# A change to a kernel

A Trainium2 kernel in raw Bass. Each change is traced through the code before it is run; then its result is given, and at the end why.

## The inputs

From the reference program:

~~~python
kernel_name = 'mk_xattn_ffn_d1_seqx_r4_953d0d'
~~~

The reference program's inputs, by name, type and shape:

~~~text
x: float32 [16, 256, 256]
fside_BxSxS_0: float32 [16, 256, 256]
ctx_1024: float32 [16, 256, 256]
L0_xattn_Wq: float32 [256, 256]
L0_xattn_bq: float32 [256]
L0_xattn_Wk: float32 [256, 256]
L0_xattn_bk: float32 [256]
L0_xattn_Wv: float32 [256, 256]
L0_xattn_bv: float32 [256]
L0_xattn_Wp: float32 [256, 256]
L0_xattn_bp: float32 [256]
L0_ffn_w_router: float32 [256, 8]
L0_ffn_w_gating: float32 [256, 8]
L0_ffn_w_gate: float32 [8, 256, 1024]
L0_ffn_w_up: float32 [8, 256, 1024]
L0_ffn_w_down: float32 [8, 1024, 256]
~~~

## The kernel

This version passes the check below. Parts that the changes do not touch are left out, as marked.

~~~python
from contextlib import ExitStack
import concourse.bass as bass
from concourse import mybir
ALU = mybir.AluOpType
ACT = mybir.ActivationFunctionType
AX = mybir.AxisListType
F32 = mybir.dt.float32
F32R = mybir.dt.float32r
F16 = mybir.dt.float16
BF16 = mybir.dt.bfloat16
P = 128
SLOTS = 4
# ... lines 13 to 15 left out
def kernel_body(nc, x, ctx1, ctx2, Wq, bq, Wk, bk, Wv, bv, Wp, bp, w_router, w_gating,
                              w_gate, w_up, w_down, out):
    B, N, D = x.shape
    E, _, F = w_gate.shape
    HD = 16
    H = D // HD
    QT = N // P
    KC = 4
    NK = KC * P
    DC = D // P
    STEPS = H * QT
    AHEAD = 8
    QRING = 4
    BEHIND = 5
    RING = 8
    PAIRS = H // 2
    HS = SLOTS * HD
    VW = 3 * HD + 1
# ... lines 34 to 39 stand in the diff
    GB = 2
    PN = GB * N
    GROUPS = B // GB
    FC = 2
# ... lines 44 to 50 left out
    FTURNS = FSTEPS // STEPS
    START = GB * STEPS + 19
    CLOSED = START // STEPS + GB
# ... lines 54 to 61 left out
    with ExitStack() as ctx:
        def sem(name):
            return ctx.enter_context(nc.semaphore(name))
# ... lines 65 to 73 left out
        Pt = [sb(f"Pt{i}", [P, 2 * N]) for i in range(RING)]
# ... lines 75 to 77 left out
        ident_r = sb("ident_r", [P, P], F32R)
# ... lines 79 to 85 left out
        X = sb("X", [P, QT, D])
# ... lines 87 to 94 left out
        zT_hi, zT_lo = xT_hi, xT_lo
        cT_hi, cT_lo = sb("cT_hi", [P, DC, N], F32R), sb("cT_lo", [P, DC, N], F32R)
        QF = sb("QF", [P, QT, D])
        KVM = sb("KVM", [P, QT + KC, D])
# ... lines 99 to 104 stand in the diff
        KTs = sb("KTs", [P, PAIRS, NK], F32R)
        VS = sb("VS", [P, KC, H, VW], BF16)
        vres = sb("vres", [P, KC, 4 * HD])
        negmax = sb("negmax", [P, 2, 4])
        avs = sb("avs", [P, OCT, HD])
# ... lines 110 to 127 left out
        cwT = sb("cwT", [E, N])
# ... lines 129 to 135 left out
        W = [dict(g=(sb(f"wg_hi{n}", [P, DC, UF], F32R), sb(f"wg_lo{n}", [P, DC, UF], F32R)),
# ... lines 137 to 147 left out
        class Count:
            def __init__(self, name, per):
                self.sem, self.per = sem(name), per
# ... lines 151 to 158 left out
        x1t_in = [sem(f"x1t_in{k}") for k in range(GB)]; y_out = [sem(f"y_out{k}") for k in range(GB)]
        w_in = [sem(f"w_in{n}") for n in range(5)]; b_in = [sem(f"b_in{m}") for m in range(4)]; b_scaled = sem("b_scaled")
        ident_done = sem("ident_done"); const_ready = sem("const_ready")
        w_high = sem("w_high"); w_low = sem("w_low")
        x_in = Count("x_in", 16); c1_in = Count("c1_in", 16); c2_in = Count("c2_in", 16)
        xr_in = Count("xr_in", 16); xb_done = Count("xb_done", 1)
        x1_out = Count("x1_out", 16); cw_out = Count("cw_out", 16)
        st_done = Count("st_done", 2); mv_done = Count("mv_done", 5); ve_done = Count("ve_done", 1)
        rstd_done = Count("rstd_done", 1); xn_done = Count("xn_done", 2)
        xT_ps = Count("xT_ps", 1); xT_h = Count("xT_h", 1); xT_l = Count("xT_l", 1)
        cT_ps = Count("cT_ps", 1); cT_h = Count("cT_h", 1); cT_l = Count("cT_l", 1)
        q_ps = Count("q_ps", 1); q_done = Count("q_done", 1)
        kv_ps = Count("kv_ps", 2); kv_done = Count("kv_done", 2)
# ... lines 172 to 178 stand in the diff
        t_ps = Count("t_ps", 32); exp_done = Count("exp_done", 32)
        lo_dve = Count("lo_dve", STEPS // OCT * len(DVE_LOW)); lo_pool = Count("lo_pool", STEPS - lo_dve.per)
        av_ps = Count("av_ps", 32)
        avs_done = Count("avs_done", 4); rsum_done = Count("rsum_done", 4); att_done = Count("att_done", 4)
        aT_ps = Count("aT_ps", 1); aT_h = Count("aT_h", 1); aT_l = Count("aT_l", 1)
        o_ps = Count("o_ps", 1); x1_done = Count("x1_done", 1)
        st2_done = Count("st2_done", 2); mv2_done = Count("mv2_done", 5); ve2_done = Count("ve2_done", 1)
        rstd2_done = Count("rstd2_done", 1); x2_done = Count("x2_done", 2)
        x2T_ps = Count("x2T_ps", 1); x2T_h = Count("x2T_h", 1); x2T_l = Count("x2T_l", 1)
        lg_ps = Count("lg_ps", 1); lgs_done = Count("lgs_done", 1); lmax_done = Count("lmax_done", 1); ldif_done = Count("ldif_done", 1)
        lexp_done = Count("lexp_done", 2); lsum_done = Count("lsum_done", 1)
        cprod_done = Count("cprod_done", 1); csum_done = Count("csum_done", 2)
        cden_done = Count("cden_done", 1); crec_done = Count("crec_done", 1); cw_done = Count("cw_done", 1)
        cwT_ps = Count("cwT_ps", 1); cwT_done = Count("cwT_done", 1)
        CONSTS = 9
        LAST = (START + FSTEPS) // STEPS
        class Turn:
            def __init__(self, b):
                self.b = b
                self.closed = (b - CLOSED) // GB if b >= CLOSED and (b - CLOSED) % GB == 0 else None
                self.qs_at, self.ks_at, self.ms_at = (10, 8, 5) if b == -1 else (18, 12, 13)
            def has(self, d):
                return 0 <= self.b + d < B
            def wait(self, eng, count, d, nth):
                if (self.b + d) * count.per + nth > 0:
                    eng.wait_ge(count.sem, (self.b + d) * count.per + nth)
            def at(self, d):
                return bass.ds(self.b + d, 1)
            def f(self, step):
                f = self.b * STEPS + step - START
                return f if 0 <= f < FSTEPS else None
        def wait_for(eng, counter, nth):
            if nth > 0:
                eng.wait_ge(counter, nth)
        def turns(body):
            for b in range(-2, LAST + 1):
                body(Turn(b))
# ... lines 216 to 235 stand in the diff
        def items_of(b):
            present = [(s, name, k, d) for s, name, k, d in ITEMS if released(b, name, k, d)]
            if b == -1:
                present = [(FIRST_AT[name][k] if name in FIRST_AT else s, name, k, d) for s, name, k, d in present]
            return sorted(present)
        items, last_in = {}, {}
        for b in range(-2, LAST + 1):
            for step, name, k, d in items_of(b):
                joint = b * STEPS + step >= START
                one = joint or len(items) % 2 == 0
                items[b, step] = (name, k, d, one, last_in.get(one, []))
                last_in[one] = released(b, name, k, d)
                if not joint:
                    last_early = dict(last_in)
        def misc(turn, step):
            return items.get((turn.b, step), (None, None, None, None, None))
        def bank(one):
            return ps_m[:] if one else ps_o[:, 1, :]
        def wait_all(eng, freed):
            for counter, value in freed:
                eng.wait_ge(counter, value)
        def score_bank(j):
            return ps_s[0] if j - AHEAD >= START else ps_s[j % 2]
        def wait_scores_read(eng, j):
            wait_for(eng, max_done.sem, j if j - AHEAD >= START else j - 1)
        def key_bank(j):
            return ps_t[0] if j >= START else ps_t[j % 2]
        def wait_keys_read(eng, j):
            wait_for(eng, exp_done.sem, j if j >= START else j - 1)
# ... lines 265 to 274 left out
        def item_at(step, ahead):
            i = step + ahead
            return (i // STEPS, i % STEPS)
# ... lines 278 to 294 left out
        def slots(stack, t, a, b, step):
            return stack[:, t * H:(t + QT) * H, a:b:step, :]
        def heads_twice(flat):
            v = flat.rearrange("p t (h d) -> p (t h) d", d=HD)
            return v.unsqueeze(2).broadcast_to([P, QT * H, 2, HD])
        def heads(flat):
            return flat.rearrange("p t (h d) -> p (t h) d", d=HD)
# ... lines 302 to 306 left out
        def _(eng):
            def first_loads():
                def load_bias(m):
                    eng.dma_start(bias[:, m], (bq, bk, bv, bp)[m].rearrange("(o n) -> o n", o=1).broadcast_to([P, D])).then_inc(b_in[m], 16)
                for n, w in enumerate((Wk, Wv, Wq, Wp)):
# ... lines 312 to 314 left out
                    if n == 3:
                        eng.dma_start(VF[:, QT:KC, :], one(c2_v, Turn(-1), 1)).then_inc(c2_in.sem, 16)
# ... lines 317 to 323 left out
            def one(v, turn, d):
                return v[turn.at(d)].rearrange("o p t d -> p (o t) d")
            def body(turn):
                for step in range(STEPS):
                    if step == 0 and turn.has(-1):
                        turn.wait(eng, x1_out, -2, 16)
                        turn.wait(eng, x2_done, -2, QT)
                        eng.dma_start(X1[:], one(x_v, turn, -1)).then_inc(xr_in.sem, 16)
                    if step == 3 and turn.has(2):
                        turn.wait(eng, xn_done, 1, QT)
                        eng.dma_start(X[:], one(x_v, turn, 2)).then_inc(x_in.sem, 16)
                    if step == 5 and turn.has(2):
                        turn.wait(eng, cT_ps, 1, 1)
                        eng.dma_start(C1[:], one(c1_v, turn, 2)).then_inc(c1_in.sem, 16)
# ... lines 338 to 340 left out
                        load_weights((step - 6) // 8, 1)
                    if step == 8 and turn.has(1) and turn.b >= 0:
                        turn.wait(eng, v_3, 0, NOCT)
                        eng.dma_start(VF[:, QT:KC, :], one(c2_v, turn, 1)).then_inc(c2_in.sem, 16)
                    if step == 10 and turn.has(-1):
                        turn.wait(eng, x1_done, -1, 1)
                        eng.dma_start(x1_v[:, bass.ds((turn.b - 1) * QT, QT), :], X1[:]).then_inc(x1_out.sem, 16)
                    if step == 24 and turn.has(-1):
                        turn.wait(eng, cwT_done, -1, 1)
                        eng.dma_start(d_cw[:, bass.ds((turn.b - 1) * N, N)], cwT[:]).then_inc(cw_out.sem, 16)
                    f = turn.f(step)
                    if f is not None:
                        weights_ahead(f)
# ... lines 354 to 361 stand in the diff
            def load_weights(n, unit):
                e, quarter = unit // UPE % E, unit % UPE
                ff = slice(quarter * UF, (quarter + 1) * UF)
                w = (w_gate, w_up, w_down)[n][bass.ds(e, 1)]
# ... lines 366 to 384 left out
            def load_combine(expert):
                g, e = expert // E, expert % E
                if e == 0:
                    eng.wait_ge(cw_out.sem, 16 * GB * (g + 1))
# ... lines 389 to 391 left out
            def load_residual(g, k):
                batch = g * GB + k
                eng.wait_ge(x1_out.sem, 16 * (batch + 1))
                wait_for(eng, y_out[k], 16 * g)
                eng.dma_start(yt[k][:].rearrange("p (t n) -> p t n", n=D),
                              x1_v[:, bass.ds(batch * QT, QT), :]).then_inc(x1t_in[k], 16)
# ... lines 398 to 400 left out
            for count in (x1_out, cw_out):
                eng.wait_ge(count.sem, count.per * B)
        @block.tensor
        def _(pe):
# ... lines 405 to 407 left out
            def project(ps, col, width, a, t, w):
                n, last = 0, 3 * DC - 1
                for act, wt in passes(a, w):
                    for c in range(DC):
                        mm = pe.matmul(ps[:, col:col + width], act[:, c, t * P:(t + 1) * P], wt[:, c, :],
                                       start=(n == 0), stop=(n == last))
                        n += 1
                return mm
            def transpose_in(ps, src):
                for c in range(DC):
                    for t in range(QT):
                        mm = pe.transpose(ps[:, c * N + t * P:c * N + (t + 1) * P],
                                          src[:, t, c * P:(c + 1) * P], ident[:])
# ... lines 421 to 426 stand in the diff
                if name == "xT":
                    turn.wait(pe, xn_done, 1, QT)
                    transpose_in(ps, XN).then_inc(xT_ps.sem, 1)
                elif name == "cT":
# ... lines 431 to 433 left out
                    transpose_in(ps, C1).then_inc(cT_ps.sem, 1)
                elif name == "q":
                    turn.wait(pe, xT_h, 1, 1)
                    turn.wait(pe, xT_l, 1, 1)
                    if turn.b == -1:
                        pe.wait_ge(w_low, 3)
                    for t in range(QT):
                        mm = project(ps, t * D, D, (xT_hi, xT_lo), t, (wq_hi, wq_lo))
                    mm.then_inc(q_ps.sem, 1)
                elif name == "kv":
                    turn.wait(pe, cT_h, 1, 1)
                    turn.wait(pe, cT_l, 1, 1)
                    if turn.b == -1:
                        pe.wait_ge(w_low, 2)
                    project(ps, 0, 2 * D, (cT_hi, cT_lo), k, (wkv_hi, wkv_lo)).then_inc(kv_ps.sem, 1)
                elif name == "kT":
# ... lines 450 to 452 left out
                    if k == 0:
                        for count in (ks_h, ks_l, ms_h, ms_l):
                            turn.wait(pe, count, 1, 1)
                    for t in range(KC):
# ... lines 457 to 462 stand in the diff
                        for t in range(QT):
                            mm = pe.matmul(ps[:, t * P:(t + 1) * P], mq[k % 2][:, t, :], ident_b[:], start=True, stop=True)
                        mm.then_inc(qm_ps.sem, 1)
                    pair, da = q_ahead(k, d)
                    if turn.has(da):
                        if pair == 0:
                            turn.wait(pe, qs_h, da, 1)
                            turn.wait(pe, qs_l, da, 1)
                        for t in range(QT):
                            mm = pe.transpose(ps[:, N + t * P:N + (t + 1) * P].bitcast(F32R),
                                              stack_block(qstack, t, pair), ident_r[:])
                        mm.then_inc(qT_ps.sem, 1)
                elif name == "aT":
                    turn.wait(pe, att_done, -1, NOCT)
                    transpose_in(ps, ATT).then_inc(aT_ps.sem, 1)
                elif name == "o":
                    turn.wait(pe, aT_h, -1, 1)
                    turn.wait(pe, aT_l, -1, 1)
                    if turn.b == 1:
                        pe.wait_ge(w_low, 5)
                    for t in range(QT):
                        mm = project(ps, t * D, D, (zT_hi, zT_lo), t, (wp_hi, wp_lo))
                    mm.then_inc(o_ps.sem, 1)
                elif name == "y":
                    g = turn.closed
                    pe.wait_ge(acc_done, ADDS * (g + 1))
                    for t in range(QT):
                        for c in range(DC):
                            mm = pe.transpose(ps[:, t * D + c * P:t * D + (c + 1) * P], acc[:, c, k, t * P:(t + 1) * P], ident[:])
                    mm.then_inc(y_ps, 1)
                elif name == "x2T":
                    turn.wait(pe, x2_done, -1, QT)
                    transpose_in(ps, X2).then_inc(x2T_ps.sem, 1)
                elif name == "lg":
# ... lines 497 to 499 left out
                    for t in range(QT):
# ... lines 501 to 504 left out
                        for c in range(DC):
                            mm = pe.matmul(ps[:, col:col + 2 * E], x2_lo[:, c, t * P:(t + 1) * P], wr[:, c, 0, :],
                                           start=False, stop=(c == DC - 1))
                    mm.then_inc(lg_ps.sem, 1)
                elif name == "cwT":
                    turn.wait(pe, cw_done, -1, 1)
                    for t in range(QT):
                        mm = pe.transpose(ps[0:E, t * P:(t + 1) * P], cw[:, t, :], ident[:])
                    mm.then_inc(cwT_ps.sem, 1)
            def times_tokens(ps, f, w):
                n, g, q = 0, f // GROUP, f % FC
                for tok, wt in passes((xh[g % 2], xl[g % 2]), w):
                    for c in range(DC):
                        mm = pe.matmul(ps[:], wt[:, c, q * P:(q + 1) * P], tok[:, c].rearrange("p k n -> p (k n)"),
# ... lines 519 to 521 left out
            def gate(f):
# ... lines 523 to 525 left out
                if f % GROUP == 0:
                    for count in (x2T_h, x2T_l):
                        pe.wait_ge(count.sem, GB * (f // GROUP + 1))
# ... lines 529 to 536 left out
            def down(f):
# ... lines 538 to 541 left out
                for c in range(DC):
                    if at == 0:
                        wait_for(pe, wout_done, DC * (f // EXPERT - 1) + c + 1)
                    for n, (hid, wt) in enumerate(passes((h_hi[q], h_lo[q]), W[unit % 2]["d"])):
                        mm = pe.matmul(ps_o[:, c, :], wt[:, q, c * P:(c + 1) * P], hid[:],
                                       start=(at == 0 and n == 0), stop=(at == EXPERT - 1 and n == 2))
                    mm.then_inc(d_ps, 1)
            def before_ffn():
                pe.wait_ge(max_done.sem, START + AHEAD)
                pe.wait_ge(exp_done.sem, START)
                for count in (avs_done, rsum_done):
                    pe.wait_ge(count.sem, LAST_EARLY + 1)
# ... lines 554 to 556 left out
            def body(turn):
                for step in range(STEPS):
# ... lines 559 to 567 left out
                    for i in range(first, first + 4) if turn.has(d) and first % 4 == 0 else ():
# ... lines 569 to 573 left out
                        if i % OCT == 0:
                            turn.wait(pe, v_3, d, o + 1)
                            for count in (avs_done, rsum_done):
                                wait_for(pe, count.sem, octet_before(octet) + 1)
                        a = octet_bank(octet)[:, (i % OCT) * VW:(i % OCT + 1) * VW]
                        for kc in range(KC):
                            slot = (i // 4 * KC + kc) % RING
                            col = (h % 2) * N + qt * P
                            hi = Pt[slot][:].bitcast(BF16)
                            pe.matmul(a, hi[:, 2 * col + 1:2 * (col + P):2], VS[:, kc, h, :],
                                      start=(kc == 0), stop=False)
# ... lines 585 to 595 stand in the diff
                        pe.matmul(score_bank(j)[:], QTs[:, h // 2 % QRING, h % 2, qt * P:(qt + 1) * P],
                                  KTs[:, h // 2, :], start=True, stop=True).then_inc(s_ps.sem, 1)
                    if turn.has(0):
                        i = step
                        pair, kc = i // KC, i % KC
                        if kc == 0:
                            turn.wait(pe, qm_done, 0, 2 * pair + 2)
                        j = turn.b * STEPS + i
                        wait_keys_read(pe, j)
# ... lines 605 to 613 stand in the diff
            def tanh_of(f):
                act.wait_ge(g_ps, f + 1)
                wait_for(act, hl_done, f)
                act.activation(hf[:], ps_g[:], ACT.Tanh, scale=0.5).then_inc(tanh_done, 1)
            def high_of(f):
                act.wait_ge(hf_done, f + 1)
                act.activation(h_hi[f % FC][:], hf[:], ACT.Copy).then_inc(hh_done, 1)
            def weights_high(n, unit):
# ... lines 622 to 624 left out
                act.activation(W[unit % 2]["gud"[n]][0][:], raw_weights(n), ACT.Copy).then_inc(wh_done, 1)
            def weights_ahead(f):
# ... lines 627 to 629 left out
                elif f // FC + 2 < UNITS:
# ... lines 631 to 635 left out
            parts = [(wkv_hi[:, :, 0:D], wraw[:, 0]), (wkv_hi[:, :, D:2 * D], wraw[:, 1]), (wq_hi[:], wraw[:, 2]),
                     (wp_hi[:], wraw[:, 3]), (wr[:, :, 0, :], rraw[:])]
            act.wait_ge(ident_done, 2)
            act.activation(ident_r[:], ident[:], ACT.Copy).then_inc(ident_done, 1)
            act.activation(ident_b[:], ident[:], ACT.Copy).then_inc(ident_done, 1)
# ... lines 641 to 651 stand in the diff
                        before_ffn()
                    if f is not None:
                        if f + 1 < FSTEPS:
                            tanh_of(f + 1)
# ... lines 656 to 662 left out
                    if step == turn.qs_at and turn.has(1):
                        turn.wait(act, q_done, 1, 1)
                        turn.wait(act, qT_ps, 0, PAIRS)
                        act.activation(slots(qstack, 0, 0, 2, 1), heads_twice(QF[:]), ACT.Copy).then_inc(qs_h.sem, 1)
# ... lines 667 to 678 stand in the diff
                                turn.wait(act, kv_done, d, QT)
                                turn.wait(act, c2_in, d, 16)
                            turn.wait(act, av_ps, d - 1, OCT * (o + 1))
                            act.activation(v_part(o, 0), v_source(o), ACT.Copy).then_inc(v_1.sem, 1)
                        if step == at + 2 and turn.has(d):
                            turn.wait(act, v_r, d, o + 1)
                            act.activation(v_part(o, 1), v_rest(), ACT.Copy).then_inc(v_2.sem, 1)
                    if step == 18 and turn.has(-1):
                        turn.wait(act, ldif_done, -1, 1)
                        turn.wait(act, cprod_done, -2, 1)
                        turn.wait(act, lsum_done, -2, 1)
# ... lines 690 to 702 stand in the diff
                        d, full, hi, out_c, used = {
                            "xT": (1, xT_ps, xT_hi, xT_h, (q_ps, 1)),
                            "cT": (1, cT_ps, cT_hi, cT_h, (kv_ps, QT)),
                            "aT": (-1, aT_ps, zT_hi, aT_h, (o_ps, 1)),
# ... lines 707 to 709 left out
                        if name == "x2T":
                            wait_for(act, u_ps, GROUP * ((turn.b - 1) // GB - 1))
                        if name == "aT" and turn.has(0):
                            turn.wait(act, q_ps, 0, 1)
                        if name == "xT" and turn.has(-1):
                            turn.wait(act, o_ps, -1, 1)
                        act.activation(hi[:], ps[:].rearrange("p (c n) -> p c n", n=N), ACT.Copy).then_inc(out_c.sem, 1)
# ... lines 717 to 723 stand in the diff
                            act.wait_ge(const_ready, CONSTS)
                        if turn.has(da):
                            turn.wait(act, qT_ps, da, pair + 1)
                        if turn.has(d):
                            turn.wait(act, qm_ps, d, k + 1)
                            for h in range(2):
                                top = slice(HS * h + 2 * HD, HS * h + 2 * HD + 3)
                                act.activation(QTs[top, k % QRING, h, :], ps[top, 0:N], ACT.Copy).then_inc(qm_done.sem, 1)
                        if turn.has(da):
                            turn.wait(act, t_ps, da, KC * (pair - QRING + 1))
                            for h in range(2):
                                r = slice(HS * h, HS * h + HS)
                                act.activation(QTs[r, pair % QRING, h, :], ps[r, N:2 * N], ACT.Copy).then_inc(qT_done.sem, 1)
                    if name == "cwT":
# ... lines 738 to 743 stand in the diff
            parts = [(wkv_hi[:, :, 0:D], wkv_lo[:, :, 0:D], wraw[:, 0]), (wkv_hi[:, :, D:2 * D], wkv_lo[:, :, D:2 * D], wraw[:, 1]),
                     (wq_hi[:], wq_lo[:], wraw[:, 2]), (wp_hi[:], wp_lo[:], wraw[:, 3]), (wr[:, :, 0, :], wr[:, :, 1, :], rraw[:])]
            def split_low(n):
                hi, lo, raw = parts[n]
                dve.wait_ge(w_high, n + 1)
                dve.tensor_tensor(lo, raw, hi.bitcast(F32), ALU.subtract).then_inc(w_low, 1)
# ... lines 750 to 757 left out
            def low_of(f):
                dve.wait_ge(hh_done, f + 1)
                dve.tensor_tensor(h_lo[f % FC][:], hf[:], h_hi[f % FC][:].bitcast(F32), ALU.subtract).then_inc(hl_done, 1)
            def weigh_output(f, c):
# ... lines 762 to 766 left out
                if e == 0:
                    wait_for(dve, y_ps, GB * g)
                    part = acc[:, c].rearrange("p k n -> p (k n)")
                else:
                    wait_for(dve, acc_done, ADDS * g + DC * (e - 2) + c + 1)
                    part = wout[:, c, :]
# ... lines 773 to 778 left out
            def norm_stats(turn, d, at, step, src, src_in, stt, m, v, st_c, mv_c, ve_c, rs_c):
                if step == at:
                    turn.wait(dve, src_in, d, src_in.per)
                    turn.wait(dve, rs_c, d - 1, 1)
                    for t in range(QT):
                        dve.bn_stats(stt[:, t, :], src[:, t, :]).then_inc(st_c.sem, 1)
                if step == at + 1:
                    turn.wait(dve, st_c, d, QT)
                    dve.tensor_tensor(m[:, :, 2:4], stt[:, :, 1:3], stt[:, :, 4:6], ALU.add).then_inc(mv_c.sem, 1)
                    dve.tensor_tensor(m[:, :, 1], stt[:, :, 1], stt[:, :, 4], ALU.subtract).then_inc(mv_c.sem, 1)
# ... lines 789 to 797 left out
            def router_weights(turn, step):
                if not turn.has(-1):
                    return
                if step == 19:
                    turn.wait(dve, lexp_done, -1, 2)
                    dve.tensor_reduce(lsum[:], lexp[:], AX.X, ALU.add).then_inc(lsum_done.sem, 1)
                    dve.tensor_tensor(cprod[:], lexp[:, :, 0, :], lexp[:, :, 1, :],
                                      ALU.mult).then_inc(cprod_done.sem, 1)
                if step == 20:
# ... lines 807 to 810 left out
                    dve.tensor_reduce(csum[:], cprod[:], AX.X, ALU.add).then_inc(csum_done.sem, 1)
# ... lines 812 to 821 left out
            def normalise(turn, d, src, m, r, dst, done):
                for t in range(QT):
                    dve.tensor_scalar(dst[:, t, :], src[:, t, :], m[:, t, 0:1], r[:, t:t + 1],
                                      ALU.subtract, ALU.mult).then_inc(done.sem, 1)
            def body(turn):
                for step in range(STEPS):
# ... lines 828 to 843 left out
                    if turn.has(d) and i % OCT == OCT - 1:
                        o = i // OCT
                        a = octet_bank((turn.b + d) * NOCT + o)[:, 0:OCT * VW].rearrange("p (i w) -> p i w", w=VW)
                        turn.wait(dve, av_ps, d, i + 1)
                        turn.wait(dve, att_done, d, o)
                        dve.tensor_reduce(avs[:], a[:, :, 0:3 * HD].rearrange("p i (s d) -> p i d s", d=HD),
                                          AX.X, ALU.add).then_inc(avs_done.sem, 1)
                        dve.reciprocal(rsum[:], a[:, :, 3 * HD]).then_inc(rsum_done.sem, 1)
                    d, i = item_at(step, -BEHIND)
                    if turn.has(d) and i % OCT == OCT - 1:
# ... lines 854 to 858 left out
                        dve.tensor_tensor(
                            ATT[:, :, o * 4 * HD:(o + 1) * 4 * HD].rearrange("p t (h d) -> p h t d", d=HD),
                            avs[:].rearrange("p (h t) d -> p h t d", t=QT),
                            rsum[:].rearrange("p (h t) -> p h t", t=QT).unsqueeze(3).broadcast_to([P, OCT // QT, QT, HD]),
                            ALU.mult).then_inc(att_done.sem, 1)
                    if f is not None and f % EXPERT == EXPERT - 1:
                        weigh_output(f, 0)
                    if f is not None and f + 1 < FSTEPS:
                        low_of(f + 1)
# ... lines 868 to 886 stand in the diff
                        d, hi, lo, hi_c, lo_c, used = {
                            "xT": (1, xT_hi, xT_lo, xT_h, xT_l, (q_ps, 1)),
                            "cT": (1, cT_hi, cT_lo, cT_h, cT_l, (kv_ps, QT)),
                            "aT": (-1, zT_hi, zT_lo, aT_h, aT_l, (o_ps, 1)),
# ... lines 891 to 893 left out
                        dve.tensor_tensor(lo[:], ps[:].rearrange("p (c n) -> p c n", n=N), hi[:].bitcast(F32),
                                          ALU.subtract).then_inc(lo_c.sem, 1)
                    if name == "y":
                        dve.wait_ge(y_ps, turn.closed * GB + k + 1)
                        dve.wait_ge(x1t_in[k], 16 * (turn.closed + 1))
                        dve.tensor_tensor(yt[k][:], ps[:], yt[k][:], ALU.add).then_inc(y_done, 1)
                    if name == "kv":
                        turn.wait(dve, kv_ps, 1, k + 1)
                        if k == 0:
                            turn.wait(dve, ks_l, 0, 1)
# ... lines 904 to 907 left out
                        dve.tensor_tensor(KVM[:, k:k + QT + 1:QT, :], ps[:].rearrange("p (s n) -> p s n", n=D), bias[:, 1:3, :],
                                          ALU.add).then_inc(kv_done.sem, 1)
# ... lines 910 to 925 left out
                    if name == "lg":
                        parts = ps[:, 0:QT * 4 * E].rearrange("p (t s e) -> p t s e", t=QT, s=2)
                        lg = lgs[:].rearrange("p t (g e) -> p t g e", g=2)
                        turn.wait(dve, lg_ps, -1, 1)
                        dve.tensor_reduce(lgs[:], parts.rearrange("p t s e -> p t e s"), AX.X, ALU.add).then_inc(lgs_done.sem, 1)
                        turn.wait(dve, lgs_done, -1, 1)
                        dve.tensor_reduce(lmax[:], lg, AX.X, ALU.max).then_inc(lmax_done.sem, 1)
                        turn.wait(dve, lmax_done, -1, 1)
                        turn.wait(dve, lexp_done, -2, 2)
                        dve.tensor_tensor(ldif[:], lg, lmax[:].unsqueeze(3).broadcast_to([P, QT, 2, E]),
                                          ALU.subtract).then_inc(ldif_done.sem, 1)
                    if step == 29 and turn.has(2):
# ... lines 938 to 943 stand in the diff
            pool.memset(ident[:], 0.0).then_inc(ident_done, 1)
            pool.wait_ge(ident_done, 1)
            pool.affine_select(out=ident[:], in_=ident[:], compare_op=ALU.not_equal, fill=1.0, base=0,
                               pattern=[[-1, P]], channel_multiplier=1).then_inc(ident_done, 1)
            pool.memset(neg_half[:], -0.5).then_inc(const_ready, 1)
            pool.memset(zeros[:], 0.0).then_inc(const_ready, 1)
            pool.memset(kstack[:, :, 2, 3:HD].bitcast(F32), 0.0).then_inc(const_ready, 1)
            pool.memset(kstack[:, :, 2, 0:3].bitcast(F32), 1.0).then_inc(const_ready, 1)
            pool.memset(qstack[:, :, 2, :].bitcast(F32), 0.0).then_inc(const_ready, 1)
            pool.memset(VS[:, :, :, 3 * HD:VW], 1.0).then_inc(const_ready, 1)
            for m in mq:
                pool.memset(m[:], 0.0).then_inc(const_ready, 1)
            def take_off(turn, d, o, s, src, part_done, res, res_done):
                turn.wait(pool, part_done, d, o + 1)
                pool.tensor_tensor(res, src, v_part(o, s), ALU.subtract).then_inc(res_done.sem, 1)
            def weights_low(n, unit):
                hi, lo = W[unit % 2]["gud"[n]]
                pool.wait_ge(wh_done, 3 * unit + n + 1)
                pool.tensor_tensor(lo[:], raw_weights(n), hi[:].bitcast(F32), ALU.subtract).then_inc(wl_done, 1)
# ... lines 963 to 969 left out
            def add_output(f):
                expert = f // EXPERT
                g, e = expert // E, expert % E
                for c in range(DC):
                    part = acc[:, c].rearrange("p k n -> p (k n)")
                    pool.wait_ge(wout_done, DC * expert + c + 1)
                    wait_for(pool, acc_done, ADDS * g + DC * (e - 2) + c + 1)
                    pool.tensor_tensor(part, part, wout[:, c, :], ALU.add).then_inc(acc_done, 1)
            pool.wait_ge(const_ready, 2)
            def body(turn):
                for step in range(STEPS):
                    d, i = item_at(step, AHEAD - 1)
                    if turn.has(d) and i % 4 == 3:
                        pair = i // 4
# ... lines 984 to 987 left out
                        turn.wait(pool, max_done, d, i + 1)
                        turn.wait(pool, qm_ps, d, pair - 1)
# ... lines 990 to 993 left out
                        turn.wait(pool, mq_h, d, pair + 1)
                        pool.tensor_tensor(cols[:, :, :, 2 * HD + 1], nm, cols[:, :, :, 2 * HD],
                                           ALU.subtract).then_inc(mq_m.sem, 1)
                        pool.tensor_tensor(rest, nm, cols[:, :, :, 2 * HD], ALU.subtract).then_inc(mq_m.sem, 1)
                        turn.wait(pool, mq_m, d, 2 * pair + 2)
                        pool.tensor_tensor(cols[:, :, :, 2 * HD + 2], rest, cols[:, :, :, 2 * HD + 1],
                                           ALU.subtract).then_inc(mq_l.sem, 1)
# ... lines 1001 to 1014 left out
                    if turn.has(d) and not by_dve(i):
                        turn.wait(pool, exp_done, d, i + 1)
                        slot = i % RING
                        pool.tensor_tensor(Pt_lo[slot][:], Pt[slot][:], Pt[slot][:].bitcast(BF16)[:, 1::2],
                                           ALU.subtract).then_inc(lo_pool.sem, 1)
# ... lines 1020 to 1024 left out
                            take_off(turn, d, o, 1, v_rest(), v_2, v_part(o, 2), v_3)
                    if step == turn.qs_at and turn.has(1):
                        turn.wait(pool, qs_h, 1, 1)
                        pool.tensor_tensor(slots(qstack, 0, 3, 4, 1)[:, :, 0, :], heads(QF[:]),
                                           slots(qstack, 0, 0, 1, 1)[:, :, 0, :].bitcast(F32),
# ... lines 1030 to 1043 stand in the diff
                    if f is not None:
                        weights_ahead(f)
                        if f % EXPERT == EXPERT - 1 and f // EXPERT % E > 0:
                            add_output(f)
            turns(body)
# ... lines 1049 to 1070 left out
~~~

## The check

Each version is built for the chip and then run in the instruction-level simulator with its race detector on. The run must end, and the outputs must be finite and agree with the reference within bounds. A version can fail by a data race, a semaphore race, a deadlock, NaN or inf, wrong values, a read of memory that it has not written, or a refusal by the build. The simulator fills memory that was never written with NaN and refuses most reads of bytes that still belong to an earlier tile.

## Change 1, to the kernel above

~~~diff
--- before.py
+++ after.py
@@ -34,6 +34,8 @@
     OCT = 8
     NOCT = STEPS // OCT
     DVE_LOW = (1, 3, 5, 7)
+    QUADS = PAIRS // 2
+    FIRST_QUAD = 3
     SCALE = float(HD) ** -0.5
     T = B * N
     assert (N, D, H, B) == (256, 256, 16, 16) and F == 1024 and E == 8
@@ -99,6 +101,7 @@
         KF, VF = KVM[:, 0:QT, :], KVM[:, QT:QT + KC, :]
         qstack = sb("qstack", [P, QT * H, SLOTS, HD], F32R)
         kstack = sb("kstack", [P, KC * H, SLOTS, HD], F32R)
+        qkeys = kstack[:].rearrange("p a s d -> p (a s d)")[:, 0:KC * H * 2 * HD].rearrange("p (a s d) -> p a s d", s=2, d=HD)
         QTs = sb("QTs", [P, QRING, 2, N], F32R)
         mq = [sb(f"mq{i}", [P, QT, P], BF16) for i in range(2)]
         mrest = sb("mrest", [P, 4])
@@ -172,7 +175,7 @@
         qs_h = Count("qs_h", 1); qs_l = Count("qs_l", 1)
         ks_h = Count("ks_h", 1); ks_l = Count("ks_l", 1); ms_h = Count("ms_h", 1); ms_l = Count("ms_l", 1)
         qT_ps = Count("qT_ps", 8); qT_done = Count("qT_done", 16)
-        kT_ps = Count("kT_ps", 8); kT_done = Count("kT_done", 8)
+        kT_ps = Count("kT_ps", 8); kT_done = sem("kT_done"); ones_done = sem("ones_done")
         v_1 = Count("v_1", 4); v_r = Count("v_r", 4); v_2 = Count("v_2", 4); v_3 = Count("v_3", 4)
         s_ps = Count("s_ps", 32); max_done = Count("max_done", 32)
         mq_h = Count("mq_h", 8); mq_m = Count("mq_m", 16); mq_l = Count("mq_l", 8); qm_ps = Count("qm_ps", 8); qm_done = Count("qm_done", 16)
@@ -216,20 +219,30 @@
         ITEMS = [(0, "kT", 5, 0), (1, "kT", 6, 0), (2, "qq", 1, 0), (3, "cT", 0, 1), (4, "kT", 7, 0), (5, "aT", 0, -1),
                  (6, "qq", 2, 0), (8, "o", 0, -1), (9, "kv", 0, 1), (10, "qq", 3, 0), (11, "kv", 1, 1), (13, "xT", 0, 1),
                  (14, "qq", 4, 0), (15, "x2T", 0, -1), (16, "q", 0, 1), (17, "lg", 0, -1), (18, "qq", 5, 0), (19, "kT", 0, 1),
-                 (20, "kT", 1, 1), (21, "y", 0, 0), (22, "qq", 6, 0), (23, "cwT", 0, -1), (24, "y", 1, 0), (25, "kT", 2, 1),
-                 (26, "qq", 7, 0), (27, "kT", 3, 1), (28, "kT", 4, 1), (30, "qq", 0, 1)]
+                 (20, "kT", 1, 1), (21, "y", 0, 0), (22, "qq", 6, 0), (23, "cwT", 0, -1), (25, "kT", 2, 1),
+                 (26, "qq", 7, 0), (27, "kT", 3, 1), (28, "kT", 4, 1), (29, "y", 1, 0), (30, "qq", 0, 1),
+                 (0, "kQ", 3, 0), (19, "kQ", 0, 1), (24, "kQ", 1, 1), (27, "kQ", 2, 1)]
         FIRST_AT = {"cT": (1,), "xT": (2,), "kv": (4, 6), "q": (9,)}
         def q_ahead(k, d):
             return (k + 2) % PAIRS, d + (k + 2) // PAIRS
+        def by_quad(b):
+            return b >= FIRST_QUAD
+        def keys_done(b, pairs):
+            late = max(b - FIRST_QUAD, 0)
+            return (b - late) * PAIRS + late * 2 * QT * PAIRS + pairs * (2 * QT if by_quad(b) else 1)
         def released(b, name, k, d):
             turn = Turn(b)
+            if name in ("kT", "kQ"):
+                if not turn.has(d) or by_quad(b + d) != (name == "kQ"):
+                    return []
+                return [(kT_done, keys_done(b + d, 2 * k + 2 if name == "kQ" else k + 1))]
             if name == "y":
                 return [] if turn.closed is None else [(y_done, turn.closed * GB + k + 1)]
             if name == "qq":
                 ahead, da = q_ahead(k, d)
                 freed = [(d, qm_done, 2 * k + 2), (da, qT_done, 2 * ahead + 2)]
                 return [(count.sem, (b + at) * count.per + nth) for at, count, nth in freed if turn.has(at)]
-            count, nth = {"kT": (kT_done, k + 1), "kv": (kv_done, k + 1), "xT": (xT_l, 1), "cT": (cT_l, 1), "aT": (aT_l, 1),
+            count, nth = {"kv": (kv_done, k + 1), "xT": (xT_l, 1), "cT": (cT_l, 1), "aT": (aT_l, 1),
                           "x2T": (x2T_l, 1), "q": (q_done, 1), "o": (x1_done, 1), "lg": (ldif_done, 1),
                           "cwT": (cwT_done, 1)}[name]
             return [(count.sem, (b + d) * count.per + nth)] if turn.has(d) else []
@@ -354,8 +367,8 @@
                         combine_ahead(f)
                     if step in (10, 12) and turn.closed is not None:
                         load_residual(turn.closed, (step - 10) // 2)
-                    if step in (24, 26) and turn.closed is not None:
-                        batch = turn.closed * GB + (step - 24) // 2
+                    if step in (24, 30) and turn.closed is not None:
+                        batch = turn.closed * GB + (step - 24) // 6
                         eng.wait_ge(y_done, batch + 1)
                         eng.dma_start(out_v[:, bass.ds(batch * QT, QT), :],
                                       yt[batch % GB][:].rearrange("p (t n) -> p t n", n=D)).then_inc(y_out[batch % GB], 16)
@@ -421,6 +434,8 @@
                 return mm
             def stack_block(stack, t, pair):
                 return stack[:, t * H + 2 * pair:t * H + 2 * pair + 2].rearrange("p h s d -> p (h s d)")
+            def quad_block(t, quad):
+                return qkeys[:, t * H + 4 * quad:t * H + 4 * quad + 4].rearrange("p h s d -> p (h s d)")
             def do_misc(turn, name, k, d, one, freed):
                 ps = bank(one)
                 wait_all(pe, freed)
@@ -457,6 +472,13 @@
                         mm = pe.transpose(ps[:, t * P:(t + 1) * P].bitcast(F32R), stack_block(kstack, t, k),
                                           ident_r[:])
                     mm.then_inc(kT_ps.sem, 1)
+                elif name == "kQ":
+                    if k == 0:
+                        for count in (ks_h, ks_l, ms_h, ms_l):
+                            turn.wait(pe, count, 1, 1)
+                    for t in range(KC):
+                        mm = pe.transpose(ps[:, t * P:(t + 1) * P].bitcast(F32R), quad_block(t, k), ident_r[:])
+                    mm.then_inc(kT_ps.sem, 2)
                 elif name == "qq":
                     if turn.has(d):
                         turn.wait(pe, mq_l, d, k + 1)
@@ -585,11 +607,16 @@
                             mm = pe.matmul(a, Pt_lo[slot][:, col:col + P], VS[:, kc, h, :],
                                            start=False, stop=(kc == KC - 1))
                         mm.then_inc(av_ps.sem, 1)
+                    name, k, d, one, freed = misc(turn, step)
+                    if name:
+                        do_misc(turn, name, k, d, one, freed)
                     d, i = item_at(step, AHEAD)
                     if turn.has(d):
                         h, qt = i // QT, i % QT
                         if i % 4 == 0:
-                            turn.wait(pe, kT_done, d, h // 2 + 1)
+                            pe.wait_ge(kT_done, keys_done(turn.b + d, h // 2 + 1))
+                            if by_quad(turn.b + d):
+                                pe.wait_ge(ones_done, 2 * ((turn.b + d - FIRST_QUAD) * PAIRS + h // 2 + 1))
                             turn.wait(pe, qT_done, d, 2 * (h // 2) + 2)
                         j = (turn.b + d) * STEPS + i
                         wait_scores_read(pe, j)
@@ -605,9 +632,6 @@
                         pe.matmul(key_bank(j)[:], KTs[:, pair, kc * P:(kc + 1) * P],
                                   QTs[:, pair % QRING].rearrange("p h n -> p (h n)"),
                                   start=True, stop=True).then_inc(t_ps.sem, 1)
-                    name, k, d, one, freed = misc(turn, step)
-                    if name:
-                        do_misc(turn, name, k, d, one, freed)
             turns(body)
         @block.scalar
         def _(act):
@@ -641,11 +665,20 @@
             act.wait_ge(const_ready, 2)
             act.activation(QTs[:].rearrange("p r h n -> p (r h n)"), zeros[:, 0, 0:1].broadcast_to([P, QRING * 2 * N]),
                            ACT.Copy).then_inc(const_ready, 1)
+            def keys_out(turn, ps, pair, d):
+                turn.wait(act, t_ps, d - 1, 4 * pair + 4)
+                for h in range(2):
+                    for part in range(2):
+                        src = 2 * HD * (pair % 2 * 2 + h)
+                        dst = HS * h + 2 * HD * part
+                        act.activation(KTs[dst:dst + 2 * HD, pair, :], ps[src:src + 2 * HD, :], ACT.Copy).then_inc(kT_done, 1)
             def split_high(n):
                 hi, raw = parts[n]
                 act.wait_ge(w_in[n], 32 if n == 4 else 16)
                 act.activation(hi, raw, ACT.Copy).then_inc(w_high, 1)
+            keys_next = None
             def body(turn):
+                nonlocal keys_next
                 for step in range(STEPS):
                     f = turn.f(step)
                     if f == 0:
@@ -667,12 +700,19 @@
                     if step == turn.ks_at and turn.has(1):
                         turn.wait(act, kv_done, 1, QT)
                         turn.wait(act, kT_ps, 0, PAIRS)
-                        act.activation(slots(kstack, 0, 0, 4, 3), heads_twice(KF), ACT.Copy).then_inc(ks_h.sem, 1)
+                        if by_quad(turn.b + 1):
+                            act.activation(qkeys[:, 0:QT * H, 1, :], heads(KF), ACT.Copy).then_inc(ks_h.sem, 1)
+                        else:
+                            act.activation(slots(kstack, 0, 0, 4, 3), heads_twice(KF), ACT.Copy).then_inc(ks_h.sem, 1)
                     if step == turn.ms_at and turn.has(1):
                         turn.wait(act, c2_in, 1, 16)
                         turn.wait(act, kT_ps, 0, PAIRS)
-                        act.activation(slots(kstack, QT, 0, 4, 3), heads_twice(VF[:, QT:KC, :]),
-                                       ACT.Copy).then_inc(ms_h.sem, 1)
+                        if by_quad(turn.b + 1):
+                            act.activation(qkeys[:, QT * H:KC * H, 1, :], heads(VF[:, QT:KC, :]),
+                                           ACT.Copy).then_inc(ms_h.sem, 1)
+                        else:
+                            act.activation(slots(kstack, QT, 0, 4, 3), heads_twice(VF[:, QT:KC, :]),
+                                           ACT.Copy).then_inc(ms_h.sem, 1)
                     for o, at, d in v_at(turn):
                         if step == at and turn.has(d):
                             if o == 0:
@@ -690,13 +730,6 @@
                         for g, scale in enumerate((1.0, GATE_SCALE)):
                             act.activation(lexp[:, :, g, :], ldif[:, :, g, :], ACT.Exp,
                                            scale=scale).then_inc(lexp_done.sem, 1)
-                    if turn.has(0):
-                        i = step
-                        turn.wait(act, t_ps, 0, i + 1)
-                        turn.wait(act, av_ps, 0, KC * (i // KC) - RING + KC)
-                        if turn.b == 0 and i == 0:
-                            act.wait_ge(w_low, len(parts))
-                        act.activation(Pt[i % RING][:], key_bank(turn.b * STEPS + i)[:], ACT.Exp).then_inc(exp_done.sem, 1)
                     name, k, d, one, _ = misc(turn, step)
                     ps = bank(one) if name else None
                     if name in ("xT", "cT", "aT", "x2T"):
@@ -717,7 +750,13 @@
                     if name == "kT":
                         turn.wait(act, kT_ps, d, k + 1)
                         turn.wait(act, t_ps, d - 1, 4 * k + 4)
-                        act.activation(KTs[:, k, :], ps[:], ACT.Copy).then_inc(kT_done.sem, 1)
+                        act.activation(KTs[:, k, :], ps[:], ACT.Copy).then_inc(kT_done, 1)
+                    if name == "kQ":
+                        turn.wait(act, kT_ps, d, 2 * k + 2)
+                        keys_out(turn, ps, 2 * k, d)
+                    if keys_next:
+                        keys_out(turn, bank(keys_next[3]), 2 * keys_next[1] + 1, keys_next[2])
+                    keys_next = items[turn.b, step] if name == "kQ" else None
                     if name == "qq":
                         pair, da = q_ahead(k, d)
                         if turn.b == -1:
@@ -738,6 +777,13 @@
                         turn.wait(act, cwT_ps, -1, 1)
                         turn.wait(act, cw_out, -2, 16)
                         act.activation(cwT[:], ps[0:E, 0:N], ACT.Copy).then_inc(cwT_done.sem, 1)
+                    if turn.has(0):
+                        i = step
+                        turn.wait(act, t_ps, 0, i + 1)
+                        turn.wait(act, av_ps, 0, KC * (i // KC) - RING + KC)
+                        if turn.b == 0 and i == 0:
+                            act.wait_ge(w_low, len(parts))
+                        act.activation(Pt[i % RING][:], key_bank(turn.b * STEPS + i)[:], ACT.Exp).then_inc(exp_done.sem, 1)
             turns(body)
         @block.vector
         def _(dve):
@@ -868,19 +914,20 @@
                     if f is not None and f % EXPERT == EXPERT - 1:
                         weigh_output(f, 1)
                     router_weights(turn, step)
+                    for later in range(1, 3):
+                        name, k, d, _, _ = misc(turn, step - later)
+                        if name == "kQ":
+                            pair = 2 * k + later - 1
+                            dve.wait_ge(kT_done, keys_done(turn.b + d, pair + 1))
+                            for h in range(2):
+                                ones = slice(HS * h + 2 * HD, HS * h + 2 * HD + 3)
+                                dve.memset(KTs[ones, pair, :].bitcast(F32), 1.0).then_inc(ones_done, 1)
                     d, i = item_at(step, -1)
                     if turn.has(d) and by_dve(i):
                         turn.wait(dve, exp_done, d, i + 1)
                         slot = i % RING
                         dve.tensor_tensor(Pt_lo[slot][:], Pt[slot][:], Pt[slot][:].bitcast(BF16)[:, 1::2],
                                           ALU.subtract).then_inc(lo_dve.sem, 1)
-                    d, i = item_at(step, AHEAD)
-                    if turn.has(d):
-                        turn.wait(dve, s_ps, d, i + 1)
-                        if i % 4 == 0:
-                            turn.wait(dve, mq_l, d, i // 4 - 1)
-                        dve.tensor_reduce(negmax[:, (i // 4) % 2, i % 4:i % 4 + 1], score_bank((turn.b + d) * STEPS + i)[:], AX.X, ALU.max,
-                                          negate=True).then_inc(max_done.sem, 1)
                     name, k, d, one, _ = misc(turn, step)
                     ps = bank(one) if name else None
                     if name in ("xT", "cT", "aT", "x2T"):
@@ -938,6 +985,13 @@
                         turn.wait(dve, rstd_done, 2, 1)
                         turn.wait(dve, xT_ps, 1, 1)
                         normalise(turn, 2, X, mv, rstd, XN, xn_done)
+                    d, i = item_at(step, AHEAD)
+                    if turn.has(d):
+                        turn.wait(dve, s_ps, d, i + 1)
+                        if i % 4 == 0:
+                            turn.wait(dve, mq_l, d, i // 4 - 1)
+                        dve.tensor_reduce(negmax[:, (i // 4) % 2, i % 4:i % 4 + 1], score_bank((turn.b + d) * STEPS + i)[:], AX.X, ALU.max,
+                                          negate=True).then_inc(max_done.sem, 1)
             turns(body)
         @block.gpsimd
         def _(pool):
@@ -1030,14 +1084,14 @@
                                            ALU.subtract).then_inc(qs_l.sem, 1)
                     if step == turn.ks_at and turn.has(1):
                         turn.wait(pool, ks_h, 1, 1)
-                        pool.tensor_tensor(slots(kstack, 0, 1, 2, 1)[:, :, 0, :], heads(KF),
-                                           slots(kstack, 0, 0, 1, 1)[:, :, 0, :].bitcast(F32),
-                                           ALU.subtract).then_inc(ks_l.sem, 1)
+                        lo, hi = (qkeys[:, 0:QT * H, n, :] if by_quad(turn.b + 1) else slots(kstack, 0, 1 - n, 2 - n, 1)[:, :, 0, :]
+                                  for n in range(2))
+                        pool.tensor_tensor(lo, heads(KF), hi.bitcast(F32), ALU.subtract).then_inc(ks_l.sem, 1)
                     if step == turn.ms_at and turn.has(1):
                         turn.wait(pool, ms_h, 1, 1)
-                        pool.tensor_tensor(slots(kstack, QT, 1, 2, 1)[:, :, 0, :], heads(VF[:, QT:KC, :]),
-                                           slots(kstack, QT, 0, 1, 1)[:, :, 0, :].bitcast(F32),
-                                           ALU.subtract).then_inc(ms_l.sem, 1)
+                        lo, hi = (qkeys[:, QT * H:KC * H, n, :] if by_quad(turn.b + 1) else slots(kstack, QT, 1 - n, 2 - n, 1)[:, :, 0, :]
+                                  for n in range(2))
+                        pool.tensor_tensor(lo, heads(VF[:, QT:KC, :]), hi.bitcast(F32), ALU.subtract).then_inc(ms_l.sem, 1)
                     f = turn.f(step)
                     if (turn.b, step) in EARLY_WEIGHTS:
                         weights_low(*EARLY_WEIGHTS[turn.b, step])
~~~

### Trace

1. Hunks in order.
- QUADS and FIRST_QUAD=3 are added.
- `qkeys` is a two-slot view over the first half of `kstack`.
- `kT_done` becomes a bare semaphore, and `ones_done` is new.
- ITEMS: `y 1` moves from step 24 to 29, and kQ items come in at 0, 19, 24, 27. `keys_done` and `released` give counts.
- Sync: the second `out` store moves from step 26 to 30.
- PE: `quad_block` and a kQ branch are added, the misc item moves ahead of the score matmul, and the score waits on `ones_done`.
- ACT: `keys_out` and `keys_next` are added, the ks/ms copies get a quad form, and Exp moves after misc.
- DVE: memsets write ones into `KTs`, and the max reduction moves to the end of the step.
- Pool: the low parts get a quad form.

2. Layout of `qkeys`. KC*H*2*HD = 4*16*32 = 2048 elements per partition, out of kstack's 64*64 = 4096, so it is in bounds. A quad block is 4 heads * 32 = 128 columns. After the transpose, head n sits in rows 32n..32n+31, low part first (slot 0), high part second (slot 1). `keys_out` copies rows `2*HD*(pair%2*2+h)` to 64h and to 64h+32. KTs rows of one head are then lo, hi, lo, hi. The query stack holds hi, hi, zeros or max parts, lo. The products are q_hi*k_lo, q_hi*k_hi, the slot 2 term, and q_lo*k_hi. The old order gave the same terms. Slot 2 needs ones in rows 32..34, which the memset writes. Rows 35..47 hold finite k_lo against query zeros. The arithmetic holds.

3. Are the operands legal? The ACT copies start at partitions 0/32/64/96 and span 32. The memset starts at 32 or 96 and spans 3. PSUM is read by ACT and SBUF is written by DVE. Nothing here breaks a stated rule.

4. Semaphore counts. Batch 2, pair 8: keys_done(2,8) = 24. Batch 3, pair 1: 24+4 = 28, from two h times two parts. Batch 4: late=1, so (4-1)*8 + 32 = 56, matching 24 + 8*4. `kT_ps` rises by 2 in each of four kQ items, so 8 per batch, and `turn.wait(act, kT_ps, 0, PAIRS)` still means all transposes are done. `ones_done` rises by 2 per pair, and PE waits for 2*((b-3)*8+pair+1). Both agree.

5. Can the bank be reused while pair 2k+1 is still in it? ACT copies it one step later. `released` gives keys_done(b+d, 2k+2), so the next user of ps_m waits for both pairs. kQ at 0, 19, 24, 27 is followed by items at 2, 21 or 22, 26, and 29 or 30. Each next item is two or more steps later, so ACT reaches the copy first. At turn 2 step 19 the absolute step is 83 = START, so the joint bank is in force.

6. Overwriting KTs. `keys_out` waits for `t_ps` of the previous batch at 4*pair+4. For kQ 2 at step 27, pair 5 needs 24, reached at step 23. The score of that pair precedes it on PE, where matmuls complete in order. The memset waits on `kT_done`, so it follows the copy. Score of pair 0 at step 24 needs the ones of pair 0, issued by DVE at step 20. That is early enough.

7. Writing kstack. At turn 2 step 12 ACT writes `qkeys[:, 0:32, 1, :]` after batch 2's eight transposes, the last of which is at step 4. The Pool low part waits on `ks_h`. The memory half is elements 1024..2047, disjoint from 0..1023. PE waits on all four counts at kQ 0. No unordered pair appears.

8. The moved blocks. The PE misc item at step s waits on ACT, DVE and Pool work of earlier steps; the `qq` item needs `mq_l`, whose max was reduced at least two steps before. ACT Exp at s waits for t matmul s, which comes after misc s. DVE's max at s is waited for by score s+1 where j-AHEAD is at least START, and by score s+2 before that. These orders alone make no cycle.

9. The `y 1` move needs its consumers followed. PE transposes from `acc` and increments `y_ps`. DVE reads it in `weigh_output`: `if e == 0: wait_for(dve, y_ps, GB * g)`, before it overwrites `acc` for the next group. At which step does that happen? The W tile has UF columns and q = f % FC picks blocks of 128, so UF = 256. Then F/UF = 4 units per expert, and 4*FC = 8 turns of f. That gives EXPERT = 8 and GROUP = 64 steps, two turns. The latter agrees with CLOSED stepping by GB.

10. Numbers for g = 0 and 1. START = 2*32+19 = 83. Group 0's last f is 63, at absolute step 146, turn 4 step 18. CLOSED = 83//32+2 = 4, so turn 4 carries the y items for group 0: y 0 at step 21, y 1 formerly at 24 and now at 29. Group 1 starts with f = 64 at turn 4 step 19. Its first expert ends at f = 71, absolute 154, turn 4 step 26. There `f % EXPERT == EXPERT - 1` holds, expert = 8, g = 1, e = 0, and DVE waits for `y_ps` >= 2. Only y 0 has been issued by step 26, so `y_ps` is 1. Before the change, step 24 gave the second increment in time.

11. Can PE run ahead from 26 to 29 without DVE? The PE score matmul at turn 4 step 27 has j = 128+27+8 = 163. j-AHEAD = 155 is at least START, so `wait_scores_read` asks max_done >= 163. The reduction of index 162 belongs to DVE at step 26, and the change puts it at the very end of that step, after `weigh_output`. Its old place was also after `weigh_output(f, 0)`. PE therefore stops at step 27 and never issues y 1 at step 29. DVE stops at step 26 waiting for it. The cycle is closed.

12. The DVE definition of f is in left-out lines. DVE's `low_of(f + 1)` pairs with ACT's `tanh_of(f + 1)`, and Pool's `add_output(f)` waits for `wout_done` of the same f with f = turn.f(step). A shift of three steps in DVE alone would not fit these.

13. Store side: step 30 gives (30-24)//6 = 1, the right batch, after y 1 at 29. That closes by itself.

14. Weighing. The quad key layout, counts and banks hold. The moved `y 1` makes a wait cycle between DVE at turn 4 step 26 and PE at turn 4 step 27, on every schedule. Nothing found earlier would fail first. The forecast is a deadlock.

Verdict before the run: it deadlocks (chance of passing: 5 in 100).

### Result

The version deadlocked.

~~~text
DeadlockException: Deadlock detected!
simulate(): machine quiescent with 9 timeline(s) still parked — deadlock:
  Core 0: DVE waits for PE, PE waits for DVE.
  Core 0: DVE is stuck at I-34009 (TensorScalarPtr, kernel.py:819): y_ps (Sem117) is 1 and must be >= 2. PE I-6830 (Matmult, kernel.py:513) would add 1, but comes 62 instructions after I-6754, where PE is stuck; 14 more instructions would add to it.
  Core 0: PE is stuck at I-6754 (EventSemaphore, just before kernel.py:568): hl_done (Sem113) is 72 and must be >= 73. DVE I-34011 (TensorTensor, kernel.py:806) would add 1, but comes 1 instruction after I-34009, where DVE is stuck; 439 more instructions would add to it.
  Core 0: SP is stuck at I-381 (DMACopy, kernel.py:383): wl_done (Sem104) is 113 and must be >= 114. PL I-41080 (TensorTensor, kernel.py:1016) would add 1, but PL is stuck at it; 654 more instructions would add to it.
  Core 0: ACT is stuck at I-25501 (Activation, kernel.py:641): hl_done (Sem113) is 72 and must be >= 73. DVE I-34011 (TensorTensor, kernel.py:806) would add 1, but comes 1 instruction after I-34009, where DVE is stuck; 439 more instructions would add to it.
  Core 0: PL is stuck at I-41080 (TensorTensor, kernel.py:1016): wh_done (Sem103) is 113 and must be >= 114. ACT I-25504 (Activation, kernel.py:649) would add 1, but comes 2 instructions after I-25501, 
~~~

## Trying a fix

Steps 9 to 11 found the cycle: DVE needs `y_ps` >= 2 but has 1. The message stops PE earlier than step 11 did, before a matmul numbered 568, at `hl_done` >= 73; DVE's `low_of(72)` would add that behind the stuck `weigh_output`. The moved `y` 1 remains the fault.

~~~diff
--- before.py
+++ after.py
@@ -221,5 +221,5 @@
                  (14, "qq", 4, 0), (15, "x2T", 0, -1), (16, "q", 0, 1), (17, "lg", 0, -1), (18, "qq", 5, 0), (19, "kT", 0, 1),
                  (20, "kT", 1, 1), (21, "y", 0, 0), (22, "qq", 6, 0), (23, "cwT", 0, -1), (25, "kT", 2, 1),
-                 (26, "qq", 7, 0), (27, "kT", 3, 1), (28, "kT", 4, 1), (29, "y", 1, 0), (30, "qq", 0, 1),
+                 (26, "qq", 7, 0), (27, "kT", 3, 1), (28, "kT", 4, 1), (25, "y", 1, 0), (30, "qq", 0, 1),
                  (0, "kQ", 3, 0), (19, "kQ", 0, 1), (24, "kQ", 1, 1), (27, "kQ", 2, 1)]
         FIRST_AT = {"cT": (1,), "xT": (2,), "kv": (4, 6), "q": (9,)}
~~~

At step 25, `y` 1 precedes DVE's wait at step 26. Turns with `y` are 4 or later, so `kT` 2 is absent and the slot is free. `kQ` 1 keeps step 24. The new risk is adjacency: PE at 25 waits for pair 3, which ACT copies at 25, likely without needing PE beyond that point. The store at 30 still follows `y_done`. A fault hidden behind turn 4 remains possible. Chance of passing: 88 in 100.

The patched version passed the check.

The run confirms that `y` 1 at step 25 opens the cycle, and the whole schedule ends with right values; the patched version was not run on a chip. The patch cures the fault. It gives up the two-step gap after `kQ` 1: PE at 25 now waits for ACT's copy of pair 3. That ACT reaches that copy without PE work from beyond this point rested in part on left-out lines of the step bodies of ACT and PE; the passing run bears it out.

## Why change 1 failed

The rule comes from the code's own waits: in a static schedule of in-order engines, the producer's place must come before anything on its engine that needs work the consumer issues after its wait. `weigh_output` already held that wait in the passing kernel, and `y` 1 at step 24 protected it.

A chip would be harmed too: the circle is made of real semaphore waits, and the Trainium skill's page on debugging hangs names unsatisfiable waits as a usual cause. Chip behaviour is not run.

The trace in hindsight. The forecast was right, and step 10 decided it.

Step 11 names the wrong PE wait in "PE therefore stops at step 27" on `max_done` >= 163. The message has PE held by `hl_done`. The `max_done` wait is real but is not the one PE met.

Steps 9, 10 and 12 inferred EXPERT, GROUP and DVE's f around left-out lines, and the message's `hl_done` values agree with them. The deadlock did not test the quad layout, counts and bank reuse of steps 2 to 7 beyond the point of the stop; the patched version ran through them and passed. In turns with `y` items, step 5's "two or more steps later" no longer holds there, since `y` 1 follows `kQ` 1 by one step. The wait on the counts from `released` still protects the bank.

To carry over. When a producer item is moved later in a static schedule shared by several in-order engines, find the step at which each consumer waits for it. Then check whether the producer's engine needs anything that the consumer issues after that wait.
